# A change to a kernel

A Trainium2 kernel in raw Bass. Each change is traced through the code before it is run; then its result is given, and at the end why.

## The inputs

The reference program's inputs, by name, type and shape:

~~~text
x: float32 [2048, 512]
src: int32 [32768]
dst: int32 [32768]
edge_attr_16: float32 [32768, 16]
edge_attr_64: float32 [32768, 64]
L0_gnn_Wq: float32 [512, 512]
L0_gnn_bq: float32 [512]
L0_gnn_Wk: float32 [512, 512]
L0_gnn_bk: float32 [512]
L0_gnn_Wv: float32 [512, 512]
L0_gnn_bv: float32 [512]
L0_gnn_Wo: float32 [512, 512]
L0_gnn_bo: float32 [512]
L0_gnn_We: float32 [16, 8]
L0_gnn_be: float32 [8]
L0_mix_Wq: float32 [512, 512]
L0_mix_Wk: float32 [512, 512]
L0_mix_Wv: float32 [512, 512]
L0_mix_Wo: float32 [512, 512]
L0_mix_bo: float32 [512]
L0_mix_proj: float32 [266, 64]
L0_ffn_Wq: float32 [512, 512]
L0_ffn_Wgate: float32 [512, 4]
L0_ffn_Wk: float32 [512, 512]
L0_ffn_Wv: float32 [512, 512]
L0_ffn_Wb: float32 [512, 8]
L0_ffn_Wa: float32 [512, 8]
L0_ffn_A_log: float32 [8]
L0_ffn_dt_bias: float32 [8]
L0_ffn_Wg: float32 [512, 512]
L0_ffn_o_norm_weight: float32 [64]
L0_ffn_Wo: float32 [512, 512]
L1_gnn_W_e: float32 [64, 512]
L1_gnn_b_e: float32 [512]
L1_gnn_W1: float32 [512, 1024]
L1_gnn_b1: float32 [1024]
L1_gnn_g1: float32 [1024]
L1_gnn_beta1: float32 [1024]
L1_gnn_W2: float32 [1024, 512]
L1_gnn_b2: float32 [512]
L1_gnn_g2: float32 [512]
L1_gnn_beta2: float32 [512]
L1_gnn_eps: float32 []
L1_mix_W_qkv: float32 [1536, 512]
L1_mix_W_proj: float32 [512, 512]
L1_mix_b_proj: float32 [512]
L1_ffn_gate_weight: float32 [1, 512, 8]
L1_ffn_experts: float32 [8, 512, 512]
~~~

## The kernel

This version passes the check below. Parts that the changes do not touch are left out, as marked.

~~~python
import numpy as np
import concourse.bass as bass
from concourse import mybir
from contextlib import ExitStack
F32 = mybir.dt.float32
I32 = mybir.dt.int32
F32H = mybir.dt.float32r
BF16 = mybir.dt.bfloat16
ALU = mybir.AluOpType
AF = mybir.ActivationFunctionType
AX = mybir.AxisListType
P = 128
N, D = 2048, 512
NT = N // P
KC = D // P
H, HD = 8, 64
HV = HD + 2
G = 64
E = 32768
EC = E // P
NK = 16
HALVES = 2
GW = G // HALVES
TG = 2
EG = EC // TG + NT
# ... lines 26 to 66 left out
    at, n = {}, 0
    for name, a in parts.items():
        at[name] = (n, a.shape[1])
# ... lines 70 to 74 left out
    def up(self, by=1):
        self.total += by
        return self.sem, by
    def at(self, n):
        return self.sem, self.base + n
    def now(self):
        return self.sem, self.base + self.total
class Signals:
    def __init__(self, nc, ctx):
        self.nc, self.ctx, self.idle, self.n = nc, ctx, {"": [], "hw": [], "sw": []}, 0
    def take(self, kind=""):
        if not self.idle[kind]:
            self.n += 1
            self.idle[kind].append(Signal(self.ctx.enter_context(self.nc.semaphore(f"signal_{kind}{self.n}"))))
        return self.idle[kind].pop(0)
    def several(self, n, kind=""):
        return [self.take(kind) for _ in range(n)]
# ... lines 92 to 117 left out
def program(nc, I, const_at, out):
    PE, ACT, DVE, POOL, SP = nc.tensor, nc.scalar, nc.vector, nc.gpsimd, nc.sync
    everyone = (PE, ACT, DVE, POOL, SP)
    ctx = ExitStack()
    with ctx:
        sig = Signals(nc, ctx)
        pairs = [ctx.enter_context(nc.psum_tensor(f"bank{2 * i}", [P, 2, 512], F32)) for i in range(4)]
        bank = [pairs[i // 2][:, i % 2, :] for i in range(8)]
# ... lines 126 to 151 left out
        def tensors(s, stage):
            def sb(name, shape, dt=F32):
                return s.enter_context(nc.sbuf_tensor(f"{stage}_{name}", shape, dt))
# ... lines 155 to 160 left out
        def const(name):
            a, w = const_at[name]
            return C[:, a:a + w]
# ... lines 164 to 168 left out
        for i in range(4):
            SP.dma_start(X[:, 4 * i:4 * i + 4, :], x_tiles[:, 4 * i:4 * i + 4, :]).then_inc(*x_in[i].up(16))
            if i == 0:
                SP.dma_start(C[:, :], I["const"][:, 0:cw]).then_inc(*c_in.up(16))
# ... lines 173 to 183 left out
        sb = tensors(perf, "perf")
# ... lines 185 to 200 left out
        sb = tensors(early, "sort")
# ... lines 202 to 223 left out
        hot, run = (va2[:, i * NK * EC:(i + 1) * NK * EC].rearrange("p (b c) -> p b c", b=NK) for i in range(2))
# ... lines 225 to 253 left out
        def add_offset(first, last):
            part = rec0[:, first:last, 0:H]
            POOL.tensor_tensor(part, part, rep(be[:, :], last - first), ALU.add).then_inc(*offset.up())
# ... lines 257 to 259 left out
        def sync():
# ... lines 261 to 265 left out
            def attributes(i):
                SP.wait_ge(*turned.at(4 * (i - 1)))
# ... lines 268 to 293 left out
        def pool():
# ... lines 295 to 309 left out
            for c in range(FIRST_ROWS):
                if c % 8 == 0:
                    POOL.wait_ge(*added.at(c // 8 + 1))
# ... lines 313 to 316 left out
        def tensor():
            PE.wait_ge(*c_in.at(16))
            def edge_bias(j):
                if j == 0:
                    PE.wait_ge(*we_in.at(16 * 8))
                PE.wait_ge(*copied.at(j + 1))
                if j >= 2:
                    PE.wait_ge(*added.at(j - 1))
# ... lines 325 to 327 left out
            def squares(b):
# ... lines 329 to 333 left out
                a.then_inc(*summed.up())
# ... lines 335 to 350 left out
            for i in range(NF):
# ... lines 352 to 365 left out
                if i >= 1:
                    PE.wait_ge(*copied.at(i))
                PE.transpose(bank[2][:, 0:P], ea[:, i // 4 % 2, 8 * (i % 4):8 * (i % 4) + 8, :].rearrange("p a b -> p (a b)"),
                             ident).then_inc(*turned.up())
# ... lines 370 to 382 left out
        def scalar():
            def edge_bias(j):
                ACT.wait_ge(*biased.at(j + 1))
                ACT.activation(rec0[:, 8 * j:8 * j + 8, 0:H], bank[3 + j % 2][:, 0:64].rearrange("p (a b) -> p a b", b=H),
                               AF.Copy).then_inc(*added.up())
# ... lines 388 to 391 left out
            def gather_sums(b):
                ACT.wait_ge(*summed.at(b + 1))
                ACT.activation(sq[:, 4 * b % SQ, :], bank[5], AF.Copy).then_inc(*gathered.up())
            def set_diagonal(b):
                side, m = b // 4, b % 4
                ACT.wait_ge(*sums_turned.at(b + 1))
                ACT.activation(diag[:, side, :, 2 * m:2 * m + 2].rearrange("p (n k) i -> p n k i", n=4),
                               bank[6].rearrange("p (k n c) -> p n k c", k=4, n=4)[:, :, :, 0:2], AF.Copy,
                               scale=-0.5 * dn * dn).then_inc(*diagonal.up())
            for i in range(NF):
# ... lines 402 to 407 left out
                if i >= SQ:
                    ACT.wait_ge(*summed.at((i - SQ) // 4 + 1))
                    if (i - SQ) % 4 == 0:
                        ACT.wait_ge(*sums_turned.at((i - SQ) // 4 + 1))
                ACT.activation(sq[:, i % SQ, :], bank[i % 2], AF.Square).then_inc(*squared.up())
# ... lines 413 to 416 left out
                ACT.wait_ge(*turned.at(i + 1))
                if i >= 2:
                    ACT.wait_ge(*biased.at(i - 1))
                ACT.activation(eaT[:, i % 2, :], bank[2][:, 0:P], AF.Copy).then_inc(*copied.up())
# ... lines 421 to 525 left out
        sb = tensors(late, "mix")
# ... lines 527 to 564 left out
        def pool():
            POOL.wait_ge(*added.at(NF))
# ... lines 567 to 606 left out
        def tensor():
# ... lines 608 to 619 left out
            PE.wait_ge(*added.at(NF))
# ... lines 621 to 734 left out
        def scalar():
# ... lines 736 to 745 left out
            for n in range(NP):
# ... lines 747 to 750 left out
                for i in range(2):
                    ACT.activation(ex[:, n % 4, i, :], pairs[n % 2][:, i, 0:M], AF.Exp, bias=mk[:, t, 2 * p + i:2 * p + i + 1],
                                   scale=-1.0).then_inc(*exped.up())
            def query_exp(n):
# ... lines 755 to 760 left out
                for i in range(2):
                    ACT.activation(ex[:, n % 4, i, :], pairs[n % 2][:, i, 0:M], AF.Exp, bias=t1[:, n % 4, 1, i:i + 1],
                                   scale=-1.0).then_inc(*q_exped.up())
# ... lines 764 to 876 left out
        PER, SOME = 16, 4
# ... lines 878 to 882 left out
        bias = biased.enter_context(nc.sbuf_tensor("bias", [P, NT, HALVES, H, GW], F32))
# ... lines 884 to 887 left out
        with ExitStack() as s:
            sb = tensors(s, "bias")
            rec = sb("rec", [P, 3, PER, R0])
            hot = sb("hot", [P, 2, PER, P])
# ... lines 892 to 896 left out
            far = sb("far", [P, 2, SOME, P])
            cleared, rec1_set, apart, prepared, picked, by_pool, by_dve, summed, added = signals = sig.several(9)
            rec_in = sig.several(3, "hw")
# ... lines 900 to 902 left out
            def sync():
                for g in range(EB // PER):
                    if g >= 3:
                        SP.wait_ge(*summed.at((g - 2) * PER // TG))
                    SP.dma_start(rec[:, g % 3, :, :], table[:, g * PER:(g + 1) * PER, :]).then_inc(*rec_in[g % 3].up(16))
# ... lines 908 to 913 left out
            def scalar():
                def near(b):
                    g, ks = tiles_of(b)
                    ACT.wait_ge(*apart.at(b + 1))
                    if b * SOME >= 2 * PER:
                        ACT.wait_ge(*summed.at((b * SOME - 2 * PER + SOME) // TG))
                    ACT.activation(hot[:, g % 2, ks, :], far[:, b % 2, :, :], AF.Relu, bias=1.0, scale=-1.0
                                   ).then_inc(*prepared.up())
                for b in range(blocks):
                    g, ks = tiles_of(b)
                    ACT.wait_ge(*rec_in[g % 3].at(16 * (g // 3 + 1)))
                    if b >= 2:
                        ACT.wait_ge(*prepared.at(b - 1))
                    for k in range(SOME):
                        a = ACT.activation(far[:, b % 2, k, :], const("iota"), AF.Square,
                                           bias=rec[:, g % 3, ks.start + k, H:H + 1], scale=-1.0)
                    a.then_inc(*apart.up())
# ... lines 931 to 940 left out
            def multiply(engine, u, signal):
                i = TG * u
                g, k, q = i // PER, i % PER, i % 8
                engine.wait_ge(*picked.at(i // SOME + 1))
                if i >= 8:
                    engine.wait_ge(*summed.at((i - 8) // TG + 1))
# ... lines 947 to 950 left out
            def tensor():
                for u in range(groups):
                    i = TG * u
                    PE.wait_ge(*prepared.at(i // SOME + 1))
                    if by_vector(u):
                        PE.wait_ge(*by_dve.at(u // 5 + 1))
                    else:
                        PE.wait_ge(*by_pool.at(u - u // 5 + 1))
                    if u >= 8:
                        PE.wait_ge(*added.at(u - 7))
# ... lines 961 to 963 left out
                    a.then_inc(*summed.up())
            def vector():
                def pick(b):
                    g, ks = tiles_of(b)
                    DVE.wait_ge(*rec_in[g % 3].at(16 * (g // 3 + 1)))
                    if b * SOME >= 2 * PER:
                        DVE.wait_ge(*summed.at((b * SOME - 2 * PER + SOME) // TG))
                    DVE.tensor_tensor(col[:, g % 2, ks, :], rep(const("iota")[:, 0:GW], SOME), mid(rec[:, g % 3, ks, H + 1], GW),
                                      ALU.is_equal).then_inc(*picked.up())
# ... lines 973 to 976 left out
                for u in range(groups):
# ... lines 978 to 984 left out
                    DVE.wait_ge(*summed.at(u + 1))
                    if u >= 1:
                        DVE.wait_ge(*added.at(u))
                    DVE.tensor_tensor(flat[:, bass.ds(at, W)], flat[:, bass.ds(at, W)], bank[u % 8][:, 0:W],
                                      ALU.add).then_inc(*added.up())
# ... lines 990 to 997 left out
        with ExitStack() as s:
# ... lines 999 to 1048 left out
            def scalar():
# ... lines 1050 to 1058 left out
                def unit(u):
                    g, side, m = unit_of(u)
                    to, offset_, scale = ((qT, bq, HD ** -0.5), (kT, bk, 1.0))[side]
# ... lines 1062 to 1064 left out
                    ACT.activation(to[:, g % 2, m, :], bank[6 + u % 2][:, 0:2 * P], AF.Identity, bias=offset_[:, m:m + 1],
                                   scale=scale).then_inc(*unit_free.up())
                for u in range(8):
                    unit(u)
                for t in range(STEPS):
# ... lines 1070 to 1078 left out
                    if 1 <= t <= NT:
                        ACT.wait_ge(*turned.at(t))
# ... lines 1081 to 1098 left out
            def pool():
# ... lines 1100 to 1108 left out
                def ahead(n):
# ... lines 1110 to 1114 left out
                    if t >= 1 and n % ROWS in (2, 4, 6):
                        POOL.wait_ge(*{2: turned, 4: mixed, 6: projected}[n % ROWS].at(t))
# ... lines 1117 to 1119 left out
            def tensor():
# ... lines 1121 to 1142 left out
                for t in range(STEPS):
# ... lines 1144 to 1159 left out
                    if 1 <= t <= NT:
# ... lines 1161 to 1163 left out
                        a.then_inc(*turned.up())
# ... lines 1165 to 1167 left out
                    if 1 <= t <= NT:
                        PE.wait_ge(*pT_ready.at(t))
                        PE.wait_ge(*v_ready.at(t))
                        if t >= 3:
                            PE.wait_ge(*copied.at(t - 2))
# ... lines 1173 to 1196 left out
            def vector():
# ... lines 1198 to 1219 left out
                for t in range(STEPS):
# ... lines 1221 to 1225 left out
                    if t < NT:
# ... lines 1227 to 1233 left out
                        a.then_inc(*raw.up())
                        DVE.wait_ge(*raw.at(t + 1))
# ... lines 1236 to 1240 left out
                    if t < NT:
# ... lines 1242 to 1248 left out
                        if t >= 2:
                            DVE.wait_ge(*turned.at(t - 1))
# ... lines 1251 to 1257 left out
                    if 2 <= t < NT + 2:
                        u = t - 2
                        DVE.wait_ge(*multiplied.at(u + 1))
                        DVE.tensor_copy(sm[:, u, :], main_bank(u)[:, 0:20]).then_inc(*copied.up())
# ... lines 1262 to 1284 left out
        with ExitStack() as s:
# ... lines 1286 to 1306 left out
            product, active, squared, summed, variance, inverse, halved, scaled, placed = signals = sig.several(9)
            slots_out = sig.several(RING, "sw")
            slotg_out = sig.take("sw")
            def sync():
# ... lines 1311 to 1317 left out
                for t in range(EARLY_GATES):
                    SP.wait_ge(*active.at(3 * NT + t + 1))
                    SP.dma_start(gate_rows[t * P:(t + 1) * P, :], gates[:, t, :]).then_inc(*gates_out.up(16))
            def tensor():
                for n in range(3 * NT):
# ... lines 1323 to 1327 left out
                    if n >= BANKS:
                        PE.wait_ge(*active.at(n - BANKS + 1))
# ... lines 1330 to 1334 left out
                for t in range(EARLY_GATES):
                    n = 3 * NT + t
                    PE.wait_ge(*active.at(n - BANKS + 1))
# ... lines 1338 to 1341 left out
            def scalar():
# ... lines 1343 to 1346 left out
                ACT.activation(gt[:, 0, :, :], sm[:, :, 4:12], AF.Exp, scale=-1.0).then_inc(*beta_e.up())
                ACT.wait_ge(*size.at(1))
                ACT.activation(gt[:, 3, :, :], gt[:, 2, :, :], AF.Exp, scale=-1.0).then_inc(*soft_e.up())
# ... lines 1350 to 1353 left out
                for t in range(NT):
# ... lines 1355 to 1357 left out
                    for k in range(3):
                        n = 3 * t + k
                        ACT.wait_ge(*product.at(n + 1))
                        ACT.activation(rw[:, r, k * D:(k + 1) * D], bank[3 + n % BANKS], AF.Silu).then_inc(*active.up())
                    ACT.wait_ge(*active.at(3 * t + 2))
                    if t >= 2:
                        ACT.wait_ge(*summed.at(t - 1))
                    ACT.activation(sq[:, t % 2, :], rw[:, r, 0:2 * D], AF.Square).then_inc(*squared.up())
                for t in range(EARLY_GATES):
                    n = 3 * NT + t
                    ACT.wait_ge(*product.at(n + 1))
                    ACT.activation(gates[:, t, :], bank[3 + n % BANKS], AF.Silu).then_inc(*active.up())
            def pool():
                def put(t):
                    POOL.wait_ge(*active.at(3 * t + 3))
# ... lines 1373 to 1395 left out
            def sums(t):
                r = t % RING
                DVE.wait_ge(*squared.at(t + 1))
                DVE.tensor_reduce(ss[:, r, :], sq[:, t % 2, :].rearrange("p (h d) -> p h d", d=HD), AX.X,
                                  ALU.add).then_inc(*summed.up())
                DVE.wait_ge(*summed.at(t + 1))
                DVE.tensor_scalar(ss[:, r, :], ss[:, r, :], 1.0, 1e-6, ALU.mult, ALU.add).then_inc(*variance.up())
            def scale(t):
# ... lines 1404 to 1486 left out
        keep = layer.enter_context(nc.sbuf_tensor("keep", [P, 8 * D], F32))
        with ExitStack() as s:
# ... lines 1489 to 1532 left out
            masked, turned, kq_ready, decay_sum, decay_ready, weighed, gram, BA_ready, kd_ready, low_masked = ahead
# ... lines 1534 to 1571 left out
            for q in range(NBT):
# ... lines 1573 to 1575 left out
                for k in range(30, 0, -1):
                    at = 0.75 + (7.3 if q else 3.0) * (31 - k) / 31
                    part = at - int(at)
                    part = part + 0.5 if part < 0.18 else 0.76 + 0.66 * (part - 0.18)
# ... lines 1580 to 1602 left out
            def sync():
                for _, what, n in plan:
                    if what == "load qk":
                        if n >= 3:
                            SP.wait_ge(*turned.at(2 * (n - 3) + 2))
# ... lines 1608 to 1615 left out
                    if what == "B out":
                        SP.wait_ge(*BA_ready.at(2 * n + 2))
                        for b in range(4):
                            part = slice(32 * b, 32 * b + 32)
# ... lines 1620 to 1631 left out
                    if what == "UL in":
# ... lines 1633 to 1638 left out
                        for b in range(4):
                            part = slice(32 * b, 32 * b + 32)
                            SP.dma_start(U[part, at, :, part], block_rows(sol_u, q, tt, b)).then_inc(*ul_in[at].up(16))
# ... lines 1642 to 1650 left out
                    if what == "gate weights":
                        SP.wait_ge(*turned.at(NC))
# ... lines 1653 to 1668 left out
            def pool():
# ... lines 1670 to 1672 left out
                POOL.tensor_copy(after_half[:, :], const("after"))
                POOL.tensor_copy(mask_bits[:, 0, :], ident)
                POOL.tensor_copy(mask_bits[:, 1, :], const("outside")).then_inc(*tables.up())
# ... lines 1676 to 1702 left out
            def scalar():
# ... lines 1704 to 1706 left out
                for _, what, n in plan:
# ... lines 1708 to 1724 left out
                    if what == "kq":
                        ACT.wait_ge(*turned.at(n + 1))
# ... lines 1727 to 1757 left out
                    if what == "T copy":
                        ACT.wait_ge(*T_done.at(n + 1))
                        ACT.activation(U[0:64, t % 2, hs, 64:128], bank[3][0:64, 256:512].rearrange("p (h n) -> p h n", h=HG),
                                       AF.Copy, scale=-1.0).then_inc(*T_ready.up())
                    if what == "w":
# ... lines 1763 to 1765 left out
                        ACT.activation(flat4(w[:, :, :]), MA[:, 256:512], AF.Copy, scale=-1.0).then_inc(*w_ready.up())
            def tensor():
                PE.wait_ge(*rates_in.at(16))
                for i, c in enumerate(("upto", "ones", "after")):
                    PE.matmul(bank[i][:, 0:ST * H], const(c), gt[:, :, H:2 * H], start=True, stop=True).then_inc(*rates.up())
                PE.wait_ge(*factors.at(3))
                for _, what, n in plan:
# ... lines 1773 to 1785 left out
                    if what not in ("turn", "decay", "gram", "Z", "U", "Zb and T", "through", "solve", "sums"):
                        continue
                    if what == "Zb and T":
# ... lines 1789 to 1809 left out
                        continue
# ... lines 1811 to 1813 left out
                    ends = ((slice(0, 64), MA), (slice(64, 128), MB))
                    if what == "turn":
# ... lines 1816 to 1825 left out
                        a.then_inc(*turned.up())
# ... lines 1827 to 1839 left out
                    if what == "gram":
# ... lines 1841 to 1845 left out
                        for i in range(2):
                            for e, half in enumerate((slice(0, 64), slice(64, 128))):
# ... lines 1848 to 1908 left out
            def vector():
# ... lines 1910 to 1914 left out
                for _, what, n in plan:
# ... lines 1916 to 1936 left out
                    if what not in ("BA", "r", "state", "o"):
                        continue
# ... lines 1939 to 1997 left out
        with ExitStack() as s:
# ... lines 1999 to 2014 left out
            (first_part, mixed, squared, summed, variance, inverse, weighed, gated, ready, o_turned, oT_ready, projected,
             ended) = merged = sig.several(13)
            (stats, aggregated, variance2, inverse2, normed, shifted, begun, turned, moved, eps_set) = of_norm = sig.several(10)
            zeroed, k_done, v_done, k_ready, v_ready, kv_sum, kv_ready = of_sums = sig.several(7)
            plan = []
            for t in range(NT):
                for what, at in (("gather", -2.5), ("weigh", -0.9), ("mix", 0.0), ("square", 0.1), ("reduce", 0.22), ("pow", 0.3),
                                 ("scale", 0.45), ("turn", 0.7), ("oT", 0.8), ("project", 1.0), ("add", 1.32), ("stats", 1.34),
                                 ("pow 2", 1.4), ("norm", 1.6), ("shift", 1.7), ("store", 1.8), ("begin", 1.85), ("turn 2", 2.02),
                                 ("xnT", 2.1), ("K", 2.3), ("k", 2.55), ("V", 2.6), ("v", 2.9), ("kv", 3.3)):
                    plan.append((t + at, what, t))
# ... lines 2026 to 2028 left out
            def sync():
# ... lines 2030 to 2038 left out
                for _, what, t in plan:
# ... lines 2040 to 2042 left out
                    if what == "scale" and t == NT - 1:
# ... lines 2044 to 2048 left out
                    if what == "gather" and 4 <= t < NT - LATE_GATES:
# ... lines 2050 to 2054 left out
            def pool():
                for _, what, t in plan:
                    q = t % 4
                    if what == "gather":
# ... lines 2059 to 2091 left out
            def tensor():
# ... lines 2093 to 2097 left out
                for _, what, t in plan:
                    q = t % 4
                    if what == "turn":
# ... lines 2101 to 2116 left out
                    if what == "turn 2":
# ... lines 2118 to 2124 left out
                        a.then_inc(*turned.up())
# ... lines 2126 to 2145 left out
            def scalar():
# ... lines 2147 to 2153 left out
                for _, what, t in plan:
                    q = t % 4
                    if what == "square":
                        ACT.wait_ge(*mixed.at(t + 1))
                        ACT.activation(ab[:, q, 1, :], ab[:, q, 0, :], AF.Square).then_inc(*squared.up())
# ... lines 2159 to 2165 left out
                    if what == "begin":
# ... lines 2167 to 2169 left out
                        ACT.activation(acc[:, t, :], xn[:, t % 2, :], AF.Copy, scale=epsr[:, 0:1]).then_inc(*begun.up())
                    if what == "xnT":
                        ACT.wait_ge(*turned.at(t + 1))
# ... lines 2173 to 2182 left out
            def vector():
                DVE.wait_ge(*eps_in.at(16))
                DVE.tensor_scalar(epsr[:, :], epsr[:, :], 1.0, None, ALU.add).then_inc(*eps_set.up())
                for _, what, t in plan:
# ... lines 2187 to 2194 left out
                    if what == "reduce":
                        DVE.wait_ge(*squared.at(t + 1))
                        DVE.tensor_reduce(ss[:, q, :], ab[:, q, 1, :].rearrange("p (h d) -> p h d", d=HD), AX.X,
                                          ALU.add).then_inc(*summed.up())
                        DVE.wait_ge(*summed.at(t + 1))
# ... lines 2200 to 2202 left out
                    if what == "scale":
# ... lines 2204 to 2218 left out
                    if what == "norm":
                        DVE.wait_ge(*inverse2.at(t + 1))
                        if t >= 2:
                            DVE.wait_ge(*turned.at(t - 1))
# ... lines 2223 to 2233 left out
                for p_ in range(KC):
                    for j in range(2):
                        half, at = slice(j * HD, (j + 1) * HD), (p_ % 2 * 2 + j) * HV
# ... lines 2237 to 2244 left out
        rec = keep[:, 0:3 * PER * R1].rearrange("p (a k w) -> p a k w", a=3, k=PER)
        table = sorted_edge.rearrange("(p n) w -> p n w", p=P)
        rec_in = sig.several(3, "hw")
        with ExitStack() as s:
# ... lines 2249 to 2253 left out
            rec2 = sb("rec", [P, RB, R1])
            sc_edge, attr_in = sig.several(CB, "sw"), sig.several(CB, "hw")
            extra_in, blanked = of_edges = sig.several(2)
            (offset, q_done, q_ready, product, plus, inverse, normed, o_turned, oT_ready, projected,
             ended) = signals = sig.several(11)
            plan = []
            for i in range(NT):
                plan.append((i - 8 if i < 4 else i - 3.75, "Q", i))
                plan.append((i - 7.5 if i < 4 else i - 3.4, "q", i))
            for t in range(NT):
                for what, at in (("product", 0.0), ("o", 0.25), ("turn", 1.1), ("oT", 1.2), ("project", 1.5), ("add", 1.95)):
                    plan.append((t + at, what, t))
            plan.sort(key=lambda x: x[0])
            def sync():
# ... lines 2268 to 2277 left out
                for g in range(3):
                    SP.dma_start(rec[:, g, :, :], table[:, g * PER:(g + 1) * PER, :]).then_inc(*rec_in[g].up(16))
# ... lines 2280 to 2292 left out
            def tensor():
                PE.wait_ge(*late_in.at(32))
                for _, what, t in plan:
# ... lines 2296 to 2312 left out
                    if what == "turn":
# ... lines 2314 to 2348 left out
                        DVE.wait_ge(*inverse.at(t + 1))
                        if t >= 2:
                            DVE.wait_ge(*o_turned.at(t - 1))
                        DVE.tensor_tensor(o[:, t % 2, :].rearrange("p (a h d) -> p a h d", a=2, h=4), sums[:, :, :, 0:HD],
                                          r3.unsqueeze(3).broadcast_to([P, 2, 4, HD]), ALU.mult).then_inc(*normed.up())
                    if what == "add":
                        DVE.wait_ge(*projected.at(t + 1))
                        DVE.wait_ge(*offset.at(t + 1))
                        DVE.tensor_tensor(X[:, t, :], X[:, t, :], bank[7], ALU.add).then_inc(*ended.up())
            sync()
            pool()
            tensor()
            scalar()
            vector()
            meet(everyone, ("", signals + of_edges), ("hw", [late_in, bo_in] + attr_in), ("sw", sc_edge))
        layer.close()
        w1 = conv_layer.enter_context(nc.sbuf_tensor("mlp_w1", [P, KC, 2 * D], F32))
        w2 = keep[:, :].rearrange("p (c n) -> p c n", c=2 * KC)
        vec = conv_layer.enter_context(nc.sbuf_tensor("mlp_vec", [P, 6, 2 * KC], F32))
        wg = conv_layer.enter_context(nc.sbuf_tensor("wg3", [P, KC, FE], F32))
        w1_in, w2_in, vec_in, wg_in = sig.several(4, "hw")
        with ExitStack() as s:
            sb = tensors(s, "conv")
            we = sb("we", [P, D])
            HALF = PER // 2
            hot = sb("hot", [P, 2, PER, P], F32H)
            src = sb("src", [P, 4, 2, D])
# ... lines 2376 to 2397 stand in the diff
            def sync():
                for j in range(2):
                    SP.dma_start(we[64 * j:64 * j + 64, :], I["L1_gnn_W_e"]).then_inc(*we_in.up(16))
# ... lines 2401 to 2407 stand in the diff
                    if g == 4:
                        SP.dma_start(w1[:, :, :], rows(I["L1_gnn_W1"])).then_inc(*w1_in.up(16))
                        with nc.allow_non_contiguous_dma(reason="small columns"):
                            for i, (n, w) in enumerate((("b1", 8), ("g1", 8), ("beta1", 8), ("b2", 4), ("g2", 4), ("beta2", 4))):
                                SP.dma_start(vec[:, i, 0:w], I["L1_gnn_" + n].rearrange("(c p) -> p c", p=P)).then_inc(*vec_in.up(16))
                        SP.dma_start(wg[:, :, :], rows(I["L1_ffn_gate_weight"][0])).then_inc(*wg_in.up(16))
            def pool():
                for _, what, n in plan:
                    if what == "gather":
                        g, k = n // HALF, 2 * (n % HALF)
                        POOL.wait_ge(*rec_in[g % 3].at(16 * (g // 3 + 1)))
                        if n >= 4:
                            POOL.wait_ge(*raw.at(n - 3))
                        for j in range(2):
                            POOL.indirect_dma_start(
                                out=src[:, n % 4, j, :], out_offset=None, in_=xn_rows,
                                in_offset=bass.IndirectOffsetOnAxis(ap=rec[:, g % 3, k + j, 65:66].bitcast(I32), axis=0)
                            ).then_inc(*src_in[n % 4].up(16))
# ... lines 2426 to 2432 stand in the diff
                        PE.wait_ge(*packed.at(g + 1))
                        if n >= 3:
                            PE.wait_ge(*raw.at(n - 2))
                        PE.transpose(bank[2 + 2 * q][:, 0:P], att[:, g % 2, k // 2, :], ident).then_inc(*turned.up())
                    if what == "edge":
                        PE.wait_ge(*copied.at(n + 1))
                        for j in range(2):
                            half = slice(64 * j, 64 * j + 64)
                            a = PE.matmul(bank[2 + 2 * q + j][:, :], eT[half, q, :], we[half, :], start=True, stop=True)
# ... lines 2442 to 2448 stand in the diff
                            for j in range(2):
                                a = PE.matmul(bank[n % 2][:, :], hot[:, g % 2, k + j, :].bitcast(F32), msg[:, q, j, :],
                                              start=j == 0, stop=j == 1)
# ... lines 2452 to 2465 stand in the diff
                        if n >= 2:
                            ACT.wait_ge(*turned.at((n - 1) * HALF))
                        ACT.activation(att[:, n % 2, :, :].rearrange("p h (j w) -> p (h j) w", j=2), rec[:, n % 3, :, 0:64],
                                       AF.Copy).then_inc(*packed.up())
                    if what == "eT":
                        ACT.wait_ge(*turned.at(n + 1))
                        if n >= 3:
                            ACT.wait_ge(*edge_part.at(n - 2))
                        ACT.activation(eT[:, q, :], bank[2 + 2 * q][:, 0:P], AF.Copy).then_inc(*copied.up())
                    if what == "relu":
                        ACT.wait_ge(*raw.at(n + 1))
# ... lines 2477 to 2487 stand in the diff
                        g, ks = i // PER, slice(i % PER, i % PER + SOME)
                        DVE.wait_ge(*rec_in[g % 3].at(16 * (g // 3 + 1)))
# ... lines 2490 to 2496 stand in the diff
                        if n >= 3:
                            DVE.wait_ge(*summed.at(n - 2))
# ... lines 2499 to 2507 stand in the diff
                            _, starts = nc.values_load_multi_w_load_instructions(
                                bucket[0:1, 1, n:n + 4], engines=(mybir.EngineType.DVE,), min_val=0, max_val=(NT - 1) * D,
                                skip_runtime_bounds_check_because="the sort has bounded them")
                        at = starts[n % 4]
                        DVE.wait_ge(*summed.at(n + 1))
                        if n >= 1:
                            DVE.wait_ge(*added.at(n))
                        DVE.tensor_tensor(flat[:, bass.ds(at, D)], flat[:, bass.ds(at, D)], bank[n % 2][:, :],
                                          ALU.add).then_inc(*added.up())
            sync()
            pool()
            tensor()
            scalar()
            vector()
            meet(everyone, ("", signals), ("hw", [we_in] + rec_in), ("sw", src_in))
        layer = conv_layer
        NB = N // 512
        mlp = ExitStack()
        sb = tensors(mlp, "mlp")
        hT = sb("hT", [P, KC, N])
        h1 = sb("h1", [P, 2 * KC, N])
        outs = (2 * KC, KC)
        st = [sb(f"st{i}", [P, outs[i], NB, 6]) for i in range(2)]
        mv = [sb(f"mv{i}", [P, outs[i], 2]) for i in range(2)]
        turned, by_act, by_dve, back, ended = moves = sig.several(5)
        product, biased, stats, aggregated, variance, inverse, own, factors, activated = layers = [sig.several(2) for _ in range(9)]
        dst = (h1, hT)
# ... lines 2535 to 2547 left out
        def weights(x):
            if x < 4:
                for sign in (by_act, by_dve):
# ... lines 2551 to 2572 left out
        def columns(nb):
            return slice(nb * 512, (nb + 1) * 512)
        def moved(t):
            return (by_act, by_dve)[t % 2].at(t // 2 + 1)
        def tensor():
            def turn(nb):
                for t in range(4 * nb, 4 * nb + 4):
# ... lines 2580 to 2583 left out
                    a.then_inc(*turned.up())
            turn(0)
            turn(1)
            PE.wait_ge(*w1_in.at(16))
            for i in range(2 * KC * NB):
# ... lines 2589 to 2598 left out
                if i + 2 < NB:
                    turn(i + 2)
# ... lines 2601 to 2664 left out
        def scalar():
            for t in range(0, NT, 2):
                ACT.wait_ge(*turned.at(t + 1))
                ACT.activation(hT[:, :, t * P:(t + 1) * P], bank[4 + t % 4].rearrange("p (c n) -> p c n", c=KC),
                               AF.Copy).then_inc(*by_act.up())
            ACT.wait_ge(*vec_in.at(96))
            for i in range(2):
                def activate(m, part=slice(0, N)):
                    ACT.wait_ge(*factors[i].at(m + 1))
                    ACT.activation(dst[i][:, m, part], dst[i][:, m, part], AF.Silu, bias=mv[i][:, m, 0:1],
                                   scale=mv[i][:, m, 1:2]).then_inc(*activated[i].up())
                for n in range(outs[i] * NB):
                    m, nb = n // NB, n % NB
                    ACT.wait_ge(*product[i].at(n + 1))
                    ACT.activation(dst[i][:, m, columns(nb)], bank[4 * i + n % 4], AF.Identity,
                                   bias=vec[:, 3 * i, m:m + 1]).then_inc(*biased[i].up())
# ... lines 2681 to 2696 left out
        def vector():
            for t in range(1, NT, 2):
                DVE.wait_ge(*turned.at(t + 1))
                DVE.tensor_copy(hT[:, :, t * P:(t + 1) * P], bank[4 + t % 4].rearrange("p (c n) -> p c n", c=KC)
                                ).then_inc(*by_dve.up())
# ... lines 2702 to 2706 left out
            for i in range(2):
                v = 3 * i
                for n in range(outs[i] * NB):
# ... lines 2710 to 2715 left out
                    if nb < NB - 1:
                        continue
# ... lines 2718 to 2762 left out
        with ExitStack() as s:
# ... lines 2764 to 2777 left out
            (own, by_partition, over_all, equals, counted_equals, chosen, counted, marked, weighed, told, numbered,
             cleared) = signals = sig.several(12)
# ... lines 2780 to 2782 left out
            turned, xT_ready, product, ye_ready = of_experts = sig.several(4)
            def pool():
# ... lines 2785 to 2790 left out
                def bring(t):
                    if t >= 4:
                        POOL.wait_ge(*turned.at(t - 3))
# ... lines 2794 to 2808 left out
            def tensor():
# ... lines 2810 to 2825 left out
                def turn(t):
# ... lines 2827 to 2831 left out
                    a.then_inc(*turned.up())
                turn(0)
                turn(1)
                for t in range(NT):
# ... lines 2836 to 2844 left out
                    if t + 2 < NT:
                        turn(t + 2)
            def scalar():
                ACT.wait_ge(*xn_kept.now())
                for t in range(NT):
                    ACT.wait_ge(*turned.at(t + 1))
# ... lines 2851 to 2859 left out
            def vector():
# ... lines 2861 to 2869 left out
                for i in range(ROUNDS):
                    now, after = held[:, i % 2, :, :], held[:, (i + 1) % 2, 0, :]
                    k = ROUNDS - 1 - i
                    digits = const("digits")[:, 3 * k:3 * k + 3].unsqueeze(2).broadcast_to([P, 3, FE])
# ... lines 2874 to 2886 left out
                DVE.tensor_tensor(V["win"], V["g"], mid(least, NT), ALU.is_equal).then_inc(*equals.up())
# ... lines 2888 to 2912 left out
                step(DVE.tensor_tensor(hot_hi[:, :, :], rep(const("iota")[:, 0:NT], NT), mid(hi_f[:, :], NT), ALU.is_equal))
                DVE.tensor_tensor(found[:, :, 0, :], hot_hi[:, :, :], mid(const("number"), NT), ALU.mult)
                DVE.tensor_tensor(found[:, :, 1, :], hot_hi[:, :, :], mid(w_of[:, :], NT), ALU.mult).then_inc(*weighed.up())
                for i in range(4):
                    DVE.tensor_tensor(hot_lo[:, 4 * i:4 * i + 4, :], rep(const("iota"), 4), mid(lo_f[:, 4 * i:4 * i + 4], P),
                                      ALU.is_equal).then_inc(*marked.up())
# ... lines 2919 to 2934 left out
            meet(everyone, ("", signals + of_experts), ("hw", ew_in + [x_kept, x_out, xn_kept]), ("sw", xe_in + ye_out))
        mlp.close()
        layer.close()
def kernel(**inputs):
# ... lines 2939 to 2943 left out
    for name, a in list(inputs.items()) + [("const", table), ("L0_mix_projT", np.asarray(inputs["L0_mix_proj"]).T),
# ... lines 2945 to 2956 left out
~~~

## The check

Each version is built for the chip and then run in the instruction-level simulator with its race detector on. The run must end, and the outputs must be finite and agree with the reference within bounds. A version can fail by a data race, a semaphore race, a deadlock, NaN or inf, wrong values, a read of memory that it has not written, or a refusal by the build. The simulator fills memory that was never written with NaN and refuses most reads of bytes that still belong to an earlier tile. The race detector takes semaphore waits and drains, with what follows from them, as order. Queue order serves between TensorE's matmuls and transposes, except in the row-tile case below; on another engine it does not order a compute instruction's write after an earlier compute instruction's read, whatever the distance. It also counts as data races, when nothing orders them, two engines on one PSUM bank and 32-partition quadrant, reads included; two matmuls from different row tiles of one tiling mode into one bank and quadrant; and two Pool instructions in which different Q7 cores both read or both write the same 16 partitions, the cores being counted from each operand's start partition. A wait on an engine's compute instruction covers its earlier compute instructions. Most reads of SBUF or PSUM bytes last written under another tensor's name are refused, padding included.

## Change 1, to the kernel above

~~~diff
--- before.py
+++ after.py
@@ -2376,22 +2376,36 @@
             msg = sb("msg", [P, 3, 2, D])
             high, low = (sb(n, [P, 2, 2, D], F32H) for n in ("high", "low"))
             eT = sb("eT", [P, 3, P])
+            far = sb("far", [P, 2, SOME, P])
             att = sb("att", [P, 2, HALF, P])
             flat = acc[:, :, :].rearrange("p t d -> p (t d)")
             we_in = sig.take("hw")
             src_in = sig.several(4, "sw")
-            packed, prepared, turned, copied, edge_part, raw, active, lowered, summed, added = signals = sig.several(10)
+            (packed, by_act, by_dve, apart, turned, copied, edge_part, raw, active, lowered, summed,
+             added) = signals = sig.several(12)
+            USED = (E - 1 + NT * (TG * P - 1)) // (TG * P)
+            EVERY = 2
             def in_halves(n):
-                return n % 4 == 1
+                return n % EVERY == 1
+            def on_scalar(b):
+                return True
+            def scalars(b):
+                return sum(on_scalar(x) for x in range(b))
+            def hot_ready(b):
+                return by_act.at(scalars(b) + 1) if on_scalar(b) else by_dve.at(b - scalars(b) + 1)
             plan = []
-            for n in range(EG):
-                for what, at in (("gather", -3.9), ("turn", -3.05), ("eT", -2.9), ("edge", -2.15), ("raw", -1.8), ("relu", -1.25),
+            for n in range(USED):
+                for what, at in (("gather", -3.9), ("turn", -3.5), ("eT", -3.4), ("edge", -2.15), ("raw", -1.8), ("relu", -1.25),
                                  ("sum", 0.0), ("add", 0.6)):
                     plan.append((n + at, what, n))
                 if in_halves(n):
                     plan.append((n - 0.7, "low", n))
-                if n % 2 == 0:
+                if n % 2 == 0 and not on_scalar(n // 2):
                     plan.append((n - 2.2, "hot", n // 2))
+                if n % 2 == 0 and on_scalar(n // 2):
+                    plan.append((n - 3.9, "far", (n // 2, 0)))
+                    plan.append((n - 2.9, "far", (n // 2, 1)))
+                    plan.append((n - 2.1, "near", n // 2))
                 if n % HALF == 0:
                     plan.append((n - 3.0, "pack", n // HALF))
             plan.sort(key=lambda x: x[0])
@@ -2401,7 +2415,8 @@
                 for g in range(3, EG // HALF):
                     n = (g - 2) * HALF
                     SP.wait_ge(*packed.at(g - 2))
-                    SP.wait_ge(*prepared.at(2 * n // SOME))
+                    b = 2 * n // SOME
+                    SP.wait_ge(*by_act.at(scalars(b)))
                     for q in range(4):
                         SP.wait_ge(*src_in[q].at(32 * len(range(q, n, 4))))
                     SP.dma_start(rec[:, g % 3, :, :], table[:, g * PER:(g + 1) * PER, :]).then_inc(*rec_in[g % 3].up(16))
@@ -2426,7 +2441,7 @@
             def tensor():
                 PE.wait_ge(*we_in.at(32))
                 for _, what, n in plan:
-                    if what in ("hot", "pack"):
+                    if what in ("hot", "far", "near", "pack"):
                         continue
                     g, k, q = n // HALF, 2 * (n % HALF), n % 3
                     if what == "turn":
@@ -2442,7 +2457,7 @@
                         a.then_inc(*edge_part.up())
                     if what == "sum":
                         PE.wait_ge(*active.at(n + 1))
-                        PE.wait_ge(*prepared.at(2 * n // SOME + 1))
+                        PE.wait_ge(*hot_ready(n // 2))
                         if n >= 2:
                             PE.wait_ge(*added.at(n - 1))
                         if not in_halves(n):
@@ -2452,14 +2467,37 @@
                             a.then_inc(*summed.up())
                             continue
                         for j in range(2):
-                            PE.matmul(bank[n % 2][:, :], hot[:, g % 2, k + j, :], high[:, n // 4 % 2, j, :], start=j == 0, stop=False)
-                        PE.wait_ge(*lowered.at(n // 4 + 1))
+                            PE.matmul(bank[n % 2][:, :], hot[:, g % 2, k + j, :], high[:, n // EVERY % 2, j, :], start=j == 0,
+                                      stop=False)
+                        PE.wait_ge(*lowered.at(n // EVERY + 1))
                         for j in range(2):
-                            a = PE.matmul(bank[n % 2][:, :], hot[:, g % 2, k + j, :], low[:, n // 4 % 2, j, :], start=False,
+                            a = PE.matmul(bank[n % 2][:, :], hot[:, g % 2, k + j, :], low[:, n // EVERY % 2, j, :], start=False,
                                           stop=j == 1)
                         a.then_inc(*summed.up())
             def scalar():
                 for _, what, n in plan:
+                    if what == "far":
+                        b, part = n
+                        i = SOME * b
+                        g = i // PER
+                        if part == 0:
+                            ACT.wait_ge(*rec_in[g % 3].at(16 * (g // 3 + 1)))
+                            if scalars(b) >= 2:
+                                ACT.wait_ge(*by_act.at(scalars(b) - 1))
+                        for k in range(2 * part, 2 * part + 2):
+                            a = ACT.activation(far[:, scalars(b) % 2, k, :], const("iota"), AF.Square,
+                                               bias=rec[:, g % 3, i % PER + k, 64:65], scale=-1.0)
+                        a.then_inc(*apart.up())
+                        continue
+                    if what == "near":
+                        i = SOME * n
+                        g, ks = i // PER, slice(i % PER, i % PER + SOME)
+                        ACT.wait_ge(*apart.at(2 * scalars(n) + 2))
+                        if i >= 2 * PER:
+                            ACT.wait_ge(*summed.at((i - 2 * PER + SOME) // 2))
+                        ACT.activation(hot[:, g % 2, ks, :], far[:, scalars(n) % 2, :, :], AF.Relu, bias=1.0, scale=-1.0
+                                       ).then_inc(*by_act.up())
+                        continue
                     q = n % 3
                     if what == "pack":
                         ACT.wait_ge(*rec_in[n % 3].at(16 * (n // 3 + 1)))
@@ -2477,11 +2515,13 @@
                         if not in_halves(n):
                             ACT.activation(msg[:, q, :, :], msg[:, q, :, :], AF.Relu).then_inc(*active.up())
                             continue
-                        if n >= 8:
-                            ACT.wait_ge(*summed.at(n - 7))
-                        ACT.activation(high[:, n // 4 % 2, :, :], msg[:, q, :, :], AF.Relu).then_inc(*active.up())
+                        if n >= 2 * EVERY:
+                            ACT.wait_ge(*summed.at(n - 2 * EVERY + 1))
+                        ACT.activation(high[:, n // EVERY % 2, :, :], msg[:, q, :, :], AF.Relu).then_inc(*active.up())
             def vector():
                 for _, what, n in plan:
+                    if what in ("far", "near"):
+                        continue
                     q = n % 3
                     if what == "hot":
                         i = SOME * n
@@ -2490,7 +2530,7 @@
                         if i >= 2 * PER:
                             DVE.wait_ge(*summed.at((i - 2 * PER + SOME) // 2))
                         DVE.tensor_tensor(hot[:, g % 2, ks, :], rep(const("iota"), SOME), mid(rec[:, g % 3, ks, 64], P),
-                                          ALU.is_equal).then_inc(*prepared.up())
+                                          ALU.is_equal).then_inc(*by_dve.up())
                     if what == "raw":
                         DVE.wait_ge(*edge_part.at(n + 1))
                         DVE.wait_ge(*src_in[n % 4].at(32 * (n // 4 + 1)))
@@ -2499,9 +2539,10 @@
                         DVE.tensor_tensor(msg[:, q, :, :], pairs[1 + q][:, :, :], src[:, n % 4, :, :], ALU.add).then_inc(*raw.up())
                     if what == "low":
                         DVE.wait_ge(*active.at(n + 1))
-                        if n >= 8:
-                            DVE.wait_ge(*summed.at(n - 7))
-                        DVE.scalar_tensor_tensor(low[:, n // 4 % 2, :, :], msg[:, q, :, :], 0.0, high[:, n // 4 % 2, :, :].bitcast(F32),
+                        if n >= 2 * EVERY:
+                            DVE.wait_ge(*summed.at(n - 2 * EVERY + 1))
+                        DVE.scalar_tensor_tensor(low[:, n // EVERY % 2, :, :], msg[:, q, :, :], 0.0,
+                                                 high[:, n // EVERY % 2, :, :].bitcast(F32),
                                                  ALU.max, ALU.subtract).then_inc(*lowered.up())
                     if what == "add":
                         if n % 4 == 0:
~~~

### Trace

1. The hunks, in order.
 - Setup: adds `far` [P, 2, 4, P] fp32. `prepared` becomes `by_act`, `by_dve` and `apart`. It adds `USED` and `EVERY = 2`, and `on_scalar` always returns True.
 - Plan: the loop runs over `USED`. "turn" moves from -3.05 to -3.5 and "eT" from -2.9 to -3.4. It adds "far" at -3.9 and -2.9 and "near" at -2.1. "pack" stays at `n - 3.0`.
 - sync: the wait on `prepared` becomes a wait on `by_act`.
 - tensor: skips "far" and "near", waits on `hot_ready`, and indexes `high`/`low` by `n // EVERY % 2`.
 - scalar: adds "far" (Square into `far`) and "near" (Relu into `hot`), and `high` gets new waits.
 - vector: skips "far"/"near", increments `by_dve`, and "low" is re-indexed.

2. Sizes. EG = 128 + 16 = 144. USED = (32767 + 16·255)//256 = 36847//256 = 143. Does one dropped group lose edges? The sum of ceil(c/256) over 16 buckets is at most (32768 + 4080)/256 = 143.9, so 143 groups hold all of them. `bucket[0:1, 1, n:n + 4]` at n = 140 ends at 144, which is within EG. `far` adds 2·4·128·4 = 4096 bytes per partition. The stage total cannot be formed from the printed lines.

3. Recycling of `rec`. For g = 3, n = 8 and b = 16//4 = 4, so the wait is `by_act.at(4)`: nears 0 to 3, which are all the batches of group 0. Each near waits on both far parts, so the reads of `rec` column 64 are over. For g = 17, n = 120, b = 60, and batches 56 to 59 belong to group 14, the slot's previous owner. `packed.at(g - 2)` and the `src_in` waits cover the other readers. This closes.

4. `far` and `apart`. Batch b makes two increments of `apart`. near(b) waits for 2b + 2, which is exactly both parts. far(b, 0) with b ≥ 2 waits `by_act.at(b - 1)`, which is near b-2, the previous reader of slot b % 2. For b = 2 that is `by_act` 1, near 0. Plan keys for b = 5: 6.1, 7.1, near 7.9, then far(6, 0) at 8.1, so increments stay in batch order. This closes.

5. `hot`. near(8) has i = 32 and waits `summed.at(2)`, sums 0 and 1, which read batch 0 in the same slot. Sum n waits `hot_ready(n // 2)` = `by_act.at(n//2 + 1)`. This closes. `by_dve` has no user because no "hot" enters the plan. The Relu writes `F32H` from fp32, the kind of write that `high` also takes. Relu(1 - d²) of integer distances gives 1 at zero and 0 elsewhere.

6. `high`/`low` with EVERY = 2. Odd n = 1, 3, 5 take slots 0, 1, 0. n = 5 waits `summed.at(2)`, which covers sum 1, the previous reader. `lowered.at(n // 2 + 1)` is 1, 2, 3 for n = 1, 3, 5, the order in which "low" is issued. Sum n-4 has waited on `lowered`, so the DVE read of `high` is over before the ACT rewrite. `msg[q]` is rewritten by raw n only after `summed.at(n - 2)`, which follows low n-3. For n = 141: slot 70 % 2 = 0, `lowered` 71. This closes.

7. Moved keys, PSUM side. Does turn n at n - 3.5 still find its bank free? It writes `bank[2 + 2 * q]` after `raw.at(n - 2)`, raw n-3, planned at n - 4.8. `eT` slot n % 3 waits `edge_part.at(n - 2)`, edge n-3, planned at n - 5.15. Those dependencies come earlier in plan order, so the waits can be met.

8. Moved keys, `att` side. What does turn n need from ACT? `PE.wait_ge(*packed.at(g + 1))` stands before `PE.transpose(bank[2 + 2 * q][:, 0:P], att[...], ident).then_inc(*turned.up())`. Turn 0 therefore needs `packed` at 1, which comes only from the ACT copy of "pack" 0.
 The ACT stream follows the sorted plan. Its first entries are:
 - far(0, 0), key -3.9: waits `rec_in[0]` at 16, already loaded, then two Squares.
 - eT 0, key -3.4: `ACT.wait_ge(*turned.at(n + 1))`, that is `turned` at 1.
 - pack 0, key -3.0.
 No other ACT entry lies between them: far(0, 1) is at -2.9, far(1, 0) at -1.9, eT 1 at -2.4.

9. Can the ACT stream reach pack 0? eT 0 waits for `turned` = 1. `turned` is raised only by PE's transposes. PE's first entry is turn 0 (key -3.5), which waits for `packed` = 1. `packed` is raised only by pack 0, which is issued on ACT after the wait of eT 0. The Trainium skill gives ScalarE a strict FIFO queue, so nothing behind that wait overtakes it. The cycle is ACT eT 0 → PE turn 0 → ACT pack 0 → ACT eT 0.

10. Could an earlier value satisfy either wait? Both signals are taken for this stage by `sig.several(12)` and waited through `at`, which adds `self.base`, so counts left by earlier stages are not counted. The sync part does not help, since `for g in range(3, ...)` waits on `packed` too. Before the change, the keys were turn -3.05, pack -3.0 and eT -2.9: ACT issued pack 0 first, then eT 0. Moving eT to -3.4 without the pack key inverts them. The same inversion recurs at every group start, for example eT 8 at 4.6 before pack 1 at 5.0, though the first one is enough.

11. What else happens before the stop? Pool issues gathers 0 to 3 and then waits `raw.at(1)`. DVE's first entry is raw 0, waiting on `edge_part`. SP waits on `packed`. far(0, 0) writes a fresh slot of `far` from `rec` and `const("iota")`. None of these touches bytes that another engine is using without order.

12. Weighing. The buffer counts, the halves scheme and the USED bound hold. The one fault found is certain on every schedule and met at the first group: ACT waits for a transpose whose input is packed later in the same queue. A refusal for space over 4 KiB cannot be excluded, but no printed line shows one. The forecast is a deadlock.

Verdict before the run: it deadlocks (chance of passing: 2 in 100).

### Result

The version deadlocked.

~~~text
DeadlockException: Deadlock detected!
simulate(): machine quiescent with 39 timeline(s) still parked — deadlock:
  core 0 I-27378: parked on SemWait { wait: SyncWait { sync_type: semaphore, id: 150, ant_name: Some("signal_51"), wait_mode: sem_ge_imm, wait_value: Some(145), wait_reg: None }, receive_overhead_ns: 0 }
  core 0 I-27519: parked on SemWait { wait: SyncWait { sync_type: semaphore, id: 157, ant_name: Some("signal_58"), wait_mode: sem_ge_imm, wait_value: Some(82), wait_reg: None }, receive_overhead_ns: 8 }
  core 0 I-28630: parked on SemWait { wait: SyncWait { sync_type: semaphore, id: 150, ant_name: Some("signal_51"), wait_mode: sem_ge_imm, wait_value: Some(145), wait_reg: None }, receive_overhead_ns: 29 }
  core 0 I-30414: parked on SemWait { wait: SyncWait { sync_type: semaphore, id: 154, ant_name: Some("signal_55"), wait_mode: sem_ge_imm, wait_value: Some(82), wait_reg: None }, receive_overhead_ns: 8 }
[cut]
~~~

## Trying a fix

Steps 8 and 9 found it. By order in `sig.several(12)`, `signal_51` at 145 is likely `packed.at(1)`, parked twice (PE, SP); `signal_55` at 82 `turned.at(1)`; `signal_58` at 82 `raw.at(1)`. The "eT" key -3.4 set it off; "pack" must precede it.

~~~diff
--- before.py
+++ after.py
@@ -2408,5 +2408,5 @@
                     plan.append((n - 2.1, "near", n // 2))
                 if n % HALF == 0:
-                    plan.append((n - 3.0, "pack", n // HALF))
+                    plan.append((n - 3.6, "pack", n // HALF))
             plan.sort(key=lambda x: x[0])
             def sync():
~~~

ACT now issues pack g at 8g - 3.6, before eT 8g at 8g - 3.4, so every group start is ordered. Pack g waits for `turned` at 8(g - 1), whose last turn has key 8g - 12.5, and for a load whose nears and gathers are planned well earlier. The build reached the run, so space held. The remaining risk is a fault later in this stage that the deadlock hid, in `far`, the halves or `USED`; the traced counts close. Chance of passing: 88 in 100.

The patched version passed the check.

The pass confirms that ordering pack before eT on ACT ends the deadlock, and that no later fault stops the check; it does not prove each hunk alone, and the patched version was not run on a chip. This is a cure: one key moves and no wait is added. It gives up no part of the change, only the later place of the "pack" copy in ACT's order. Moving "eT" back behind "pack" would also break the cycle, but it would undo the earlier "eT" key.

## Why change 1 failed

What decides is that a wait can be met only by an increment which does not stand behind it on the same engine, directly or through another engine. It follows from the code's waits, together with the Trainium skill's statement that the ScalarE queue is strict FIFO. The passing kernel had the same waits between "pack", "turn" and "eT", but its "pack" key -3.0 stood ahead of its "eT" key -2.9 on ACT. A chip would hang too, since the waits can never be met; the hang page of the Trainium skill lists unsatisfiable waits as a cause.

The trace in hindsight. The forecast was right. Step 9 decided it, on the stream order set out in step 8, and both hold. With the signals named by their order, which the message does not print, step 11's parked engines agree with it: Pool on the first raw, SP on the first pack. The thresholds then fit step 10's account of bases, with counts of 144 and 81 left by earlier stages. The result settles the space doubt of steps 2 and 12, since the program was built and simulated. The patched version keeps the `far`, `hot`, `high` and `low` scheme that steps 3 to 6 closed, and it passed.

To carry over. When a sort key that orders several engines' streams is moved, list each engine's first entries in the new order. Check that no wait stands ahead of the entry on the same engine which, directly or through other engines, must satisfy it, and repeat this where a rarer entry such as "pack" recurs.
